# A change to a kernel

A Trainium2 kernel in raw Bass. Each change is traced through the code before it is run; then its result is given, and at the end why.

## The inputs

From the reference program:

~~~python
kernel_name = 'mk_gnn_preln_d4_gnn_r8_f8f24a'
~~~

The reference program's inputs, by name, type and shape:

~~~text
x: float32 [6250, 64]
src: int32 [206250]
dst: int32 [206250]
edge_attr_5: float32 [206250, 5]
edge_attr_64: float32 [206250, 64]
edge_weight: float32 [206250]
L0_gnn_W1: float32 [64, 64]
L0_gnn_b1: float32 [64]
L0_gnn_W2: float32 [64, 64]
L0_gnn_b2: float32 [64]
L0_gnn_W3: float32 [64, 64]
L0_gnn_b3: float32 [64]
L1_gnn_W1: float32 [64, 64]
L1_gnn_b1: float32 [64]
L1_gnn_W2: float32 [64, 64]
L1_gnn_b2: float32 [64]
L2_gnn_Wh: float32 [64, 64]
L2_gnn_bh: float32 [64]
L2_gnn_Wm: float32 [64, 64]
L2_gnn_bm: float32 [64]
L2_gnn_We: float32 [192, 64]
L2_gnn_be: float32 [64]
L2_gnn_Wl: float32 [64, 64]
L2_gnn_r1_W1: float32 [64, 64]
L2_gnn_r1_b1: float32 [64]
L2_gnn_r1_W2: float32 [64, 64]
L2_gnn_r1_b2: float32 [64]
L2_gnn_r2_W1: float32 [64, 64]
L2_gnn_r2_b1: float32 [64]
L2_gnn_r2_W2: float32 [64, 64]
L2_gnn_r2_b2: float32 [64]
L2_gnn_r3_W1: float32 [64, 64]
L2_gnn_r3_b1: float32 [64]
L2_gnn_r3_W2: float32 [64, 64]
L2_gnn_r3_b2: float32 [64]
L3_gnn_W_lin: float32 [64, 128]
L3_gnn_b_lin: float32 [128]
L3_gnn_W_edge: float32 [5, 128]
L3_gnn_b_edge: float32 [128]
L3_gnn_att: float32 [1, 2, 128]
L3_gnn_bias: float32 [64]
~~~

## The kernel

This version passes the check below. Parts that the changes do not touch are left out, as marked.

~~~python
from contextlib import ExitStack
import concourse.bass as bass
from concourse import mybir
F32 = mybir.dt.float32
BF16 = mybir.dt.bfloat16
F16 = mybir.dt.float16
I32 = mybir.dt.int32
ALU = mybir.AluOpType
ACT = mybir.ActivationFunctionType
AX = mybir.AxisListType
P = 128
D = 64
N = 6250
E = 206250
NH = -(-N // P)
NP = NH * P
LAST = N - (NH - 1) * P
U = 8
BC = 96
NB = -(-E // (P * BC))
CE = NB * BC
EP = CE * P
EI = CE // (2 * U)
PAIR = 2 * P
TMAX = (E + NH * (PAIR - 1)) // P
TT = -(-TMAX // (2 * U)) * 2 * U
TI = TT // (2 * U)
TX = TT + 2 * U
SLOTS = TT * P
PAD_LO = 200.0
RW = 72
RD = 2
NB5 = 5
HEADS = 2
LN_EPS = 1e-5
SLOPE = 0.2
BIG = 1e30
CH = 4
CHUNKS = [(c, min(CH, NH - c)) for c in range(0, NH, CH)]
NCH = len(CHUNKS)
LA = HEADS * D + HEADS * NB5 + HEADS
LAS = 160
TQ = TT // 4
PAIRS = U // 2
HI_BITS = 6
assert NH <= 1 << HI_BITS and PAIRS * HI_BITS <= 24 and TQ <= 512
PW = HEADS * D + 2 * HEADS
TAIL = LA - HEADS * D
MS, ND = 256, 512
NBS, NBD = -(-NP // MS), -(-NP // ND)
NCELL = NBS * NBD
K1 = NCELL + 1
UT = 2
NU = -(-((E + NCELL * UT * P) // (UT * P)) // 4) * 4
NUB = -(-(NU + 1) // P)
NT = NU * UT
ASLOTS = NT * P
BLK = MS // P * ND
PAD_S = 300.0
DIG = 3
assert BC % (2 * U) == 0 and BC + DIG <= P
BIGPOS = float(1 << 26)
PART = 5
FULL = NBD - 1
TAILS = [(0, 0, 13), (0, 13, 12), (1, 0, 13), (1, 13, 11)]
PARTS = FULL * PART + len(TAILS)
LASTSUB = (NP - FULL * ND) // P
assert LASTSUB == 1 and NH == 2 * NBS - 1
assert NBS == PART * 5 and FULL % 4 == 0 and PARTS % 4 == 0
TR_L2, TR_MEAN, TR_BACK, TR_ATT, TR_TAIL = 5, 6, 7, 8, 9
EV_PQ, EV_ATT, EV_TAIL = 5, 7, 8
class Chain:
    def __init__(self, eng, sem):
        self.eng, self.sem, self.n, self.base = eng, sem, 0, None
    def __call__(self, ins):
        ins.then_inc(self.sem, 1)
        self.n += 1
        self.eng.wait_ge(self.sem, self.n if self.base is None else self.base + self.n)
def build(nc, a, out):
    ctx = ExitStack()
    with ctx:
        def sb(name, shape, dt=F32):
            return ctx.enter_context(nc.sbuf_tensor(name, shape, dt))
        def sem(name):
            return ctx.enter_context(nc.semaphore(name))
        rec_a = nc.dram_tensor("rec_a", (ASLOTS, RD), F32).ap()
        unit_cell = nc.dram_tensor("unit_cell", (P, NUB), F32).ap()
        adj = nc.dram_tensor("adj", (NCELL + 4, P, BLK), F32).ap()
        rec_src = nc.dram_tensor("rec_src", (SLOTS, RW), F32).ap()
        q_table = [nc.dram_tensor(f"q_table{k}", (NP, D), F32).ap() for k in range(2)]
        aj_table = nc.dram_tensor("aj_table", (NP, HEADS), F32).ap()
        h_table = nc.dram_tensor("h_table", (NP, HEADS * D), F32).ap()
# ... lines 93 to 107 left out
        cell_cols = arena[:, 10 * CE:11 * CE + U]
        tmp_i = col(11, I32)
        pos_a = col(1, I32)
# ... lines 111 to 124 left out
        FT = [arena[0:D, n * NP:(n + 1) * NP] for n in range(3)]
# ... lines 126 to 144 left out
        unit_no = sb("unit_no", [P, NUB])
        cell_u = sb("cell_u", [P, NUB])
        iota16 = sb("iota16", [P, ND], F16)
        tri16 = sb("tri16", [P, P], F16)
        start_pos = sb("start_pos", [1, K1])
        pos16 = sb("pos16", [P, 2 * U])
        pos16_i = sb("pos16_i", [P, 2 * U], I32)
        pos16_p = sb("pos16_p", [P, 2 * U], I32)
        one_col = sb("one_col", [P, 2 * BC - 1], BF16)
        earlier = sb("earlier", [P, BC], BF16)
        degree = [sb(f"degree{k}", [P, NH]) for k in range(2)]
        hist_sb = sb("hist_sb", [NH, P])
# ... lines 157 to 161 left out
        acc = sb("acc", [P, NH, D])
# ... lines 163 to 170 left out
        onehot = sb("onehot", [P, 2, U, P])
        onehot_t = sb("onehot_t", [P, U * P])
        attr_t = sb("attr_t", [D, U * P])
        pay = sb("pay", [P, 2, U, RW])
        a5 = sb("a5", [P, 2, U, NB5])
        gat_flat = gat[:].rearrange("p q u d -> p (q u d)")
        oh_flat = onehot[:].rearrange("p q u l -> p (q u l)")
        oh16 = onehot[:].rearrange("p q u l -> p (q u l)").bitcast(BF16)
        bh_hi = oh16[:, 0:2 * U * NH].rearrange("p (q u h) -> p q u h", q=2, u=U)
        bh_lo = oh16[:, 2 * U * P:4 * U * P].rearrange("p (q u l) -> p q u l", q=2, u=U)
        zero_bf = sb("zero_bf", [P, ND // P * D], BF16)
        tile_iota = oh_flat[:, 0:TT]
        junk = [onehot_t[:, n * ND:n * ND + K1] for n in range(2)]
        hT = attr_t[:].rearrange("d (q n) -> d q n", q=2)
        tail_t = onehot_t[0:TAIL, :].rearrange("d (q n) -> d q n", q=2)
        zed, msg = [gat[:, q].rearrange("p u d -> p (u d)")[:, U * D:2 * U * D].rearrange("p (u d) -> p u d", u=U)
                    for q in range(2)]
        row_of = lambda n, dt=F32: hs[:].rearrange("p h d -> p (h d)")[0:1, 1024 + n * K1:1024 + (n + 1) * K1].bitcast(dt)
        h16 = h[:].rearrange("p h d -> p (h d)").bitcast(BF16)
        counts = h16[:, 0:NB * K1].rearrange("p (b k) -> p b k", b=NB)
        gat16 = gat_flat.bitcast(BF16)
        block_cnt = hs[:].rearrange("p h d -> p (h d)")[0:NB, 1024 + 5 * K1:1024 + 6 * K1]
        digits = gat16[0:NB, 0:DIG * K1].rearrange("p (g k) -> p g k", g=DIG)
        base_i = gat_flat[0:NB, 2 * K1:3 * K1].bitcast(I32)
        part_i = gat_flat[0:NB, 3 * K1:4 * K1].bitcast(I32)
        acc16 = acc[:].rearrange("p h d -> p (h d)").bitcast(F16)
        cell_oh = acc16[:, 0:2 * U * K1].rearrange("p (q j k) -> p q j k", q=2, j=U)
        s_oh = acc16[:, 0:2 * UT * MS].rearrange("p (q t s) -> p q t s", q=2, t=UT)
        d_oh = acc16[:, 2 * UT * MS:2 * UT * (MS + ND)].rearrange("p (q t s) -> p q t s", q=2, t=UT)
        stage = [gat_flat[:, 0:BLK], gat_flat[:, BLK:2 * BLK], oh_flat[:, 0:BLK], oh_flat[:, BLK:2 * BLK]]
        masked = hs[:].rearrange("p h d -> p (h d)")[:, 0:HEADS * U * P].rearrange("p (h u l) -> p h u l", h=HEADS, u=U)
        penalty = acc[:].rearrange("p h d -> p (h d)")[:, 0:U * P].rearrange("p (u l) -> p u l", u=U)
# ... lines 203 to 205 left out
        bank = [ctx.enter_context(nc.psum_tensor(f"bank{n}", [P, 512], F32)) for n in range(8)]
        w_conv = [sb(f"w_conv{k}", [D, D]) for k in range(5)]
        b_conv = [sb(f"b_conv{k}", [P, D]) for k in range(5)]
        CONVS = ["L0_gnn_W1", "L0_gnn_W2", "L0_gnn_W3", "L1_gnn_W1", "L1_gnn_W2"]
        MLPS = ["h", "r1_1", "r1_2", "m", "r2_1", "r2_2", "r3_1", "r3_2"]
# ... lines 211 to 266 left out
        v_coh = sem("v_coh")
        p_rk = sem("p_rk")
        v_sel = sem("v_sel")
# ... lines 270 to 297 left out
        PASSES = (5, 6, 7, 8)
# ... lines 299 to 312 left out
        W_LOADS = 2 * len(CONVS) + 2 * len(MLPS) + 14
        def hold(eng, s, value):
            eng.wait_ge(s, value)
            eng.sem_inc(s_passed, 1)
        def run_ahead(eng, ahead, now, after=None):
            def group(i, q, more=True):
                now(i, q)
                if more:
                    ahead(i + q, 1 - q)
                if after:
                    after(i, q)
# ... lines 324 to 329 left out
        def buckets(eng, t, i, q):
            word = eng.value_load(hi_row[t][0:1, bass.ds(i * 2 + q, 1)], min_val=0, max_val=(1 << 24) - 1)
            return [nc.s_assert_within((word >> (HI_BITS * p)) & ((1 << HI_BITS) - 1), 0, NH - 1,
                                       skip_runtime_bounds_check_because="the chip packed bucket numbers below NH")
                    for p in range(PAIRS)]
        block = ctx.enter_context(nc.Block())
        def nodes_rows(t):
            return t.rearrange("(h l) d -> l h d", l=P)
        @block.sync
        def _(sp):
# ... lines 340 to 345 left out
            sp.wait_ge(s_fillable, 2)
            sp.dma_start(rec_a.rearrange("(p t) r -> p t r", p=P), tab_a[:, 0:NT, :]).then_inc(s_filled, 16)
            sp.dma_start(rec_src.rearrange("(p g u) r -> p g (u r)", p=P, u=U),
                         pay[:, 0].rearrange("p u r -> p (u r)").unsqueeze(1).to_broadcast([P, TT // U, U * RW]))\
                .then_inc(s_filled, 16)
            sp.wait_ge(v_digits, 1)
            for g in range(DIG):
                sp.dma_start(counts[BC + g:BC + g + 1, :, :].rearrange("o b k -> o (b k)"), digits[:, g, :]).then_inc(d_digits, 16)
            sp.wait_ge(v_cellu, 1)
            sp.dma_start(unit_cell, cell_u[:]).then_inc(d_cellu, 16)
# ... lines 356 to 358 left out
            for q in range(2):
                sp.wait_ge(d_scat[0][q], EI * 16 * U)
            sp.dma_start(tab_a[:, 0:NT, :], rec_a.rearrange("(p t) r -> p t r", p=P)).then_inc(d_taba, 16)
            sp.wait_ge(v_target, 1)
            for r in range(4):
# ... lines 364 to 375 left out
            for k in range(5):
# ... lines 377 to 383 left out
                for n, (half, s0, m) in enumerate(TAILS):
                    sp.wait_ge(e_part, k * PARTS + FULL * PART + n + 1)
                    sp.dma_start(tail_ring[n][:, 0:m], by_dst[:, FULL, s0:s0 + m, half * ND:half * ND + P]).then_inc(d_adj[n], 16)
            def store_table(stage_, table, tile):
                sp.wait_ge(n_ev, NCH * (stage_ + 1))
                sp.dma_start(nodes_rows(table), tile).then_inc(d_table, 16)
            rec = rec_src.rearrange("(p t) r -> p t r", p=P)
            def load_pay(k, i, q):
                sp.dma_start(pay[:, q], rec[:, bass.ds(i * (2 * U) + q * U, U), :]).then_inc(d_pay[k][q], 16)
            def load_all_pay(k):
                if k:
                    sp.wait_ge(e_out[4 + k], 2 * TI)
                for q in range(2):
                    load_pay(k, 0, q)
                with sp.Fori(1, TI) as i:
                    for q in range(2):
                        sp.wait_ge(e_out[5 + k], i * 2 + (q - 1))
                        load_pay(k, i, q)
# ... lines 402 to 414 left out
        def _(pool):
# ... lines 416 to 418 left out
            nc.gpsimd.iota(iota_lo[:], [[1, P]], base=0, channel_multiplier=0,
                           allow_small_or_imprecise_dtypes=True).then_inc(s_const, 1)
            nc.gpsimd.iota(iota_hi[:], [[1, NH]], base=0, channel_multiplier=0,
                           allow_small_or_imprecise_dtypes=True).then_inc(s_const, 1)
            nc.gpsimd.iota(iota16[:], [[1, ND]], base=0, channel_multiplier=0,
                           allow_small_or_imprecise_dtypes=True).then_inc(s_const, 1)
            nc.gpsimd.iota(unit_no[:], [[1, NUB]], base=0, channel_multiplier=NUB,
                           allow_small_or_imprecise_dtypes=True).then_inc(s_const, 1)
            pool.wait_ge(s_const, 6)
            nc.gpsimd.affine_select(out=ident[:], in_=ident[:], compare_op=ALU.not_equal, fill=1.0,
                                    base=0, pattern=[[-1, P]], channel_multiplier=1).then_inc(s_const, 1)
            nc.gpsimd.affine_select(out=tri[:], in_=ones[:], compare_op=ALU.is_gt, fill=0.0,
                                    base=0, pattern=[[1, P]], channel_multiplier=-1).then_inc(s_const, 1)
            pool.wait_ge(p_blocks, 1)
            nc.gpsimd.iota(tile_iota, [[1, TT]], base=0, channel_multiplier=0,
                           allow_small_or_imprecise_dtypes=True).then_inc(s_tiles, 1)
            pool.wait_ge(s_filled, 32)
            for key, table in ((0, rec_a), (1, rec_src)):
                with pool.Fori(0, EI) as i:
                    for q in range(2):
                        hold(pool, a_ring[key], i * 2 + (q + 1))
                        for u in range(U):
                            src = gat64[q][:, u, 0:RD] if key == 0 else pay[:, q, u, :]
                            nc.gpsimd.indirect_dma_start(
                                table, bass.IndirectOffsetOnAxis(ring_i[:, q, u:u + 1], 0), src, None,
                                bounds_check=(SLOTS if key else ASLOTS) - 1, oob_is_err=False).then_inc(d_scat[key][q], 16)
                for q in range(2):
                    pool.wait_ge(d_scat[key][q], EI * 16 * U)
            def gather_pass(k, table, tables_stored, rows):
                pool.wait_ge(d_table, tables_stored)
                with pool.Fori(0, TI) as i:
                    for q in range(2):
                        hold(pool, e_idx[k], i * 2 + (q + 1))
                        for u in range(U):
                            nc.gpsimd.indirect_dma_start(
                                rows[q][:, u, :], None, table,
                                bass.IndirectOffsetOnAxis(ring_i[:, q, u:u + 1], 0)).then_inc(d_gat[k][q], 16)
# ... lines 456 to 460 left out
        def _(act):
            def load(dst, src):
                act.dma_start(dst, src).then_inc(s_w, 16)
                loads[0] += 1
# ... lines 465 to 490 left out
            def fill_pair(i, q):
                cols = bass.ds(i * (2 * U) + q * U, U)
                act.copy(ring_i[:, q, :], pos_a[:, cols])
                act.copy(gat64[q][:, :, 0], s_in[:, cols])
                act.copy(gat64[q][:, :, 1], d_in[:, cols]).then_inc(a_ring[0], 1)
            def fill_pairs():
                act.wait_ge(v_posa, 1)
                for q in range(2):
                    fill_pair(0, q)
                with act.Fori(1, EI) as i:
                    hold(act, v_posa, i + 1)
                    for q in range(2):
                        hold(act, d_scat[0][q], i * (16 * U))
                        fill_pair(i, q)
            at64 = a["edge_attr_64"].rearrange("(p c) d -> p c d", p=P)
            at5 = a["edge_attr_5"].rearrange("(p c) d -> p c d", p=P)
            def load_attr(i, q):
                g = i * (2 * U) + q * U
                act.dma_start(pay[:, q, :, 8:RW], at64[:, bass.ds(g, U), :]).then_inc(d_attr[q], 16)
                act.dma_start(a5[:, q], at5[:, bass.ds(g, U), :]).then_inc(d_attr[q], 16)
            def fill_record(i, q):
                cols = bass.ds(i * (2 * U) + q * U, U)
                act.copy(ring_i[:, q, :], pos_i[1][:, cols])
                act.copy(pay[:, q, :, 0], key_f0[:, cols])
                act.copy(pay[:, q, :, 1], lo_f[1][:, cols])
                act.copy(pay[:, q, :, 2:2 + NB5], a5[:, q]).then_inc(a_ring[1], 1)
# ... lines 517 to 531 left out
            def root(n):
                act.wait_ge(dve_ln, n + 1)
                act.activation(stat[:], stat2[:], ACT.Sqrt).then_inc(act_ln, 1)
            def node_copies(tr, ev, dst, rows):
                for c, (_, n) in enumerate(CHUNKS):
                    act.wait_ge(n_tr, NCH * tr + c + 1)
                    if c >= 2:
                        act.wait_ge(n_mm, NCH * ev + c - 1)
                    act.copy(dst[0:rows, c % 2, 0:n * P], bank[c % 2][0:rows, 0:n * P]).then_inc(n_cp, 1)
            with act.Fori(0, NB) as b:
                hold(act, p_cnt, b * (BC // U) + (BC // U + 2))
                act.copy(counts[0:BC, bass.ds(b, 1), :], bank[0][0:BC, 0:K1].unsqueeze(1)).then_inc(a_cnt, 1)
            fill_pairs()
            root(0)
# ... lines 546 to 557 left out
            def layer_act(j, m, dst):
                for c, (c0_, n) in enumerate(CHUNKS):
                    act.wait_ge(f_mm, NCH * j + c + 1)
                    act.activation(dst[:, c0_ * P:(c0_ + n) * P], bank[2 + c % 2][0:D, 0:n * P], ACT.Silu,
                                   bias=b_mlp[m][:, 0:1]).then_inc(f_act, 1)
            def propagate_act(k):
                def copies(i, q):
                    hold(act, e_tr[k], i * 2 + (q + 1))
                    for b in range(2):
                        act.copy(onehot_t[:, b * 512:(b + 1) * 512], bank[b][:])
                        last = act.copy(attr_t[:, b * 512:(b + 1) * 512], bank[2 + b][0:D, :])
                    last.then_inc(e_cp[k], 1)
                def silu(i, q):
                    hold(act, e_z[k], i * 2 + (q + 1))
                    act.activation(msg[:], zed[:], ACT.Silu).then_inc(e_fn[k], 1)
                run_ahead(act, copies, silu)
# ... lines 574 to 585 left out
            with act.Fori(0, TI) as i:
                for q in range(2):
                    hold(act, e_tr[2], i * 2 + (q + 1))
                    act.copy(onehot_t[:, 0:512], bank[0][:])
                    act.copy(onehot_t[:, 512:1024], bank[1][:]).then_inc(e_cp[2], 1)
            def copies(i, q):
                hold(act, e_tr[3], i * 2 + (q + 1))
                act.copy(onehot_t[:, 0:512], bank[0][:])
                act.copy(onehot_t[:, 512:1024], bank[1][:]).then_inc(e_cp[3], 1)
            def exps(i, q):
                hold(act, e_z[3], i * 2 + (q + 1))
                act.activation(ex[:], sc6[:], ACT.Exp).then_inc(e_fn[3], 1)
# ... lines 598 to 600 left out
        def _(pe):
            mm = nc.tensor.matmul
            pe.wait_ge(s_const, 8)
            pe.sem_inc(a_cnt, 1)
            with pe.Fori(0, NB) as b:
                pe.wait_ge(a_cnt, b + 1)
                for g in range(BC // U):
                    pe.wait_ge(v_chot, b * (BC // U) + (g + 1))
                    for j in range(U):
                        c = g * U + j
                        last = mm(bank[0][0:BC, 0:K1], one_col[:, BC - 1 - c:2 * BC - 1 - c], cell_oh[:, g % 2, j, :],
                                  start=c == 0, stop=c == BC - 1)
                    last.then_inc(p_cnt, 1)
            pe.wait_ge(a_cnt, NB + 1)
            for b in range(NB):
                last = mm(bank[1][0:NB, 0:K1], one_col[0:BC, BC - 1 - b:BC - 1 - b + NB], counts[0:BC, b, :],
                          start=b == 0, stop=b == NB - 1)
            last.then_inc(p_blocks, 1)
            pe.wait_ge(v_blocks, 1)
            mm(bank[2][0:1, 0:K1], ones[0:NB, 0:1], block_cnt, start=True, stop=True).then_inc(p_total, 1)
            pe.wait_ge(v_start, 1)
            mm(bank[3][0:NB, 0:K1], tri[0:NB, 0:NB], block_cnt, start=True, stop=False)
            mm(bank[3][0:NB, 0:K1], ones[0:1, 0:NB], start_pos[:], start=False, stop=True).then_inc(p_bases, 1)
            pe.wait_ge(d_digits, 16 * DIG)
            with pe.Fori(0, NB) as b:
                for c in range(BC):
                    j, q = c % U, c // U % 2
                    pe.wait_ge(v_coh, b * BC + (c + 1))
                    pe.wait_ge(v_sel, b * BC + (c + 1))
                    mm(bank[j][:, 0:K1], tri16[:], cell_oh[:, q, j, :], start=True, stop=False)
                    mm(bank[j][:, 0:K1], earlier[0:BC + DIG, c:c + 1].to_broadcast([BC + DIG, P]),
                       counts[0:BC + DIG, bass.ds(b, 1), :].rearrange("p o k -> p (o k)"), start=False, stop=True).then_inc(p_rk, 1)
            pe.wait_ge(v_sel, CE + U)
            for key in (1,):
                pe.wait_ge(v_l[2 * key], NH)
                mm(bank[0][:, 0:NH], tri[:], cnt[:], start=True, stop=True)
                mm(bank[1][:, 0:NH], ones[:], cnt[:], start=True, stop=True).then_inc(p_base, 1)
                pe.wait_ge(v_base, 1)
                for j in range(4):
                    last = mm(bank[2 + j][0:1, 0:TQ], not_first[0:NH, :], tile_ge[0:NH, j * TQ:(j + 1) * TQ],
                              start=True, stop=True)
                last.then_inc(p_hi, 1)
            for key in range(2):
                mm(bank[6][0:NH, 0:P], zero_bf[:, 0:NH], zero_bf[:, 0:P], start=True, stop=False)
                with pe.Fori(0, EI) as i:
                    for q in range(2):
                        g = i * 2 + (q + 2 * EI * key)
                        pe.wait_ge(v_oh, g + 1)
                        for u in range(U):
                            last = mm(bank[6][0:NH, 0:P], bh_hi[:, q, u, :], bh_lo[:, q, u, :],
                                      start=False, stop=False)
                        last.then_inc(p_hist, 1)
                mm(bank[6][0:NH, 0:P], zero_bf[:, 0:NH], zero_bf[:, 0:P], start=False, stop=True)\
                    .then_inc(p_hist_end, 1)
                pe.wait_ge(v_hist, key + 1)
                nc.tensor.transpose(bank[7][:, 0:NH], hist_sb[:], ident[0:NH, 0:NH]).then_inc(p_deg, 1)
            mm(bank[0][:, 0:K1], ones[0:1, :], start_u[:], start=True, stop=True).then_inc(p_units, 1)
            pe.wait_ge(s_w, 16 * W_LOADS)
            def transposes(tr, wait_h, src=h, width=D):
                def chunk(c):
                    c0_, n = CHUNKS[c]
                    if c == 0:
                        pe.wait_ge(v_h, wait_h)
                    if c >= 2:
                        pe.wait_ge(n_cp, NCH * tr + c - 1)
                    for j in range(n):
                        last = nc.tensor.transpose(bank[c % 2][0:width, j * P:(j + 1) * P], src[:, c0_ + j, :], ident[:])
                    last.then_inc(n_tr, 1)
                return chunk
# ... lines 670 to 685 left out
            def conv(k):
                def tile(slot, cell, half, b):
                    return a_ring4[slot][:, cell, half * ND + b * P:half * ND + (b + 1) * P]
                with pe.Fori(0, FULL // 4) as i:
                    for c in range(4):
# ... lines 691 to 693 left out
                        for n in range(c * PART, (c + 1) * PART):
# ... lines 695 to 701 left out
                            if n < (c + 1) * PART - 1:
                                last.then_inc(e_part, 1)
                        mm(sums, zero_bf[:, 0:P], zero_bf[:], start=False, stop=True).then_inc(e_part, 1)
                pe.wait_ge(v_chunk, k * NBD + FULL + 1)
                for n, (half, s0, cells) in enumerate(TAILS):
# ... lines 707 to 711 left out
            def build_adjacency():
                with pe.Fori(0, NU // 2) as i:
                    for q in range(2):
                        pe.wait_ge(v_uoh, i * 2 + (q + 1))
                        pe.wait_ge(v_unit, i * 2 + (q + 1))
                        for half in range(2):
                            for t in range(UT):
                                last = mm(bank[2 * q + half][:, 0:ND], s_oh[:, q, t, half * P:(half + 1) * P], d_oh[:, q, t, :],
                                          start=t == 0, stop=t == UT - 1)
                        last.then_inc(p_unit, 1)
# ... lines 722 to 733 left out
            def layer_pe(j, m, src, ready, value):
                pe.wait_ge(ready, value)
                for c, (c0_, n) in enumerate(CHUNKS):
                    if c >= 2:
                        pe.wait_ge(f_act, NCH * j + c - 1)
                    mm(bank[2 + c % 2][0:D, 0:n * P], w_mlp[m][:], src[:, c0_ * P:(c0_ + n) * P],
                       start=True, stop=True).then_inc(f_mm, 1)
            def propagate(k):
                e = 5 + k
                def transposed(i, q):
                    pe.wait_ge(e_oh[e], i * 2 + (q + 1))
                    pe.wait_ge(d_pay[k][q], i * 16 + 16)
                    for u in range(U):
                        nc.tensor.transpose(bank[u // 4][:, u % 4 * P:(u % 4 + 1) * P], onehot[:, q, u, :], ident[:])
                        last = nc.tensor.transpose(bank[2 + u // 4][0:D, u % 4 * P:(u % 4 + 1) * P],
                                                   pay[:, q, u, 8:RW], ident[:])
                    last.then_inc(e_tr[k], 1)
                def products(i, q):
                    his = buckets(pe, 1, i, q)
                    pe.wait_ge(e_cp[k], i * 2 + (q + 1))
                    for u in range(U):
                        at = attr_t[:, u * P:(u + 1) * P]
                        mm(bank[5][:, u * D:(u + 1) * D], at, w_ew[:, D:2 * D], start=True, stop=True)
                        mm(bank[4][:, u * D:(u + 1) * D], at, w_ew[:, 0:D], start=True, stop=False)
                        last = mm(bank[4][:, u * D:(u + 1) * D], onehot_t[:, u * P:(u + 1) * P],
                                  hs_flat[:, bass.ds(his[u // 2] * D, D)], start=False, stop=True)
                    last.then_inc(e_mm[k], 1)
                def sums(i, q):
                    pe.wait_ge(e_msg[k], i * 2 + (q + 1))
                    for u in range(U):
                        last = mm(bank[6 + q][:, u // 2 * D:(u // 2 + 1) * D], onehot[:, q, u, :], msg[:, u, :],
                                  start=u % 2 == 0, stop=u % 2 == 1)
                    last.then_inc(e_out[e], 1)
                run_ahead(pe, transposed, products, sums)
            def ft(c, j):
                return FT[1][:, (c * CH + j) * P:(c * CH + j + 1) * P]
# ... lines 770 to 795 left out
            def onehot_transposes(k, q):
                for u in range(U):
                    last = nc.tensor.transpose(bank[u // 4][:, u % 4 * P:(u % 4 + 1) * P], onehot[:, q, u, :], ident[:])
                last.then_inc(e_tr[k], 1)
            def look_up(k, i, q, table):
                his = buckets(pe, 1, i, q)
                pe.wait_ge(e_cp[k], i * 2 + (q + 1))
                for u in range(U):
                    last = mm(bank[7][:, u * HEADS:(u + 1) * HEADS], onehot_t[:, u * P:(u + 1) * P],
                              table[:, bass.ds(his[u // 2] * HEADS, HEADS)], start=True, stop=True)
                last.then_inc(e_mm[k], 1)
            def score_transposes(i, q):
                pe.wait_ge(e_oh[7], i * 2 + (q + 1))
                onehot_transposes(2, q)
            def masked_transposes(i, q):
                pe.wait_ge(e_msg[2], i * 2 + (q + 1))
                for u in range(U):
                    for hd in range(HEADS):
                        o = (2 * hd + u % 2) * P
                        last = nc.tensor.transpose(bank[2 + u // 2][:, o:o + P], masked[:, hd, u, :], ident[:])
                last.then_inc(e_out[7], 1)
            run_ahead(pe, score_transposes, lambda i, q: look_up(2, i, q, ai_tab), masked_transposes)
            def sum_transposes(i, q):
                pe.wait_ge(e_oh[8], i * 2 + (q + 1))
                onehot_transposes(3, q)
            def weighted_sums(i, q):
                pe.wait_ge(e_msg[3], i * 2 + (q + 1))
                for u in range(U):
                    o = u // 2 % 2 * LAS
                    last = mm(bank[2 + u // 4][:, o:o + LA], onehot[:, q, u, :], wrow[:, u, :],
                              start=u % 2 == 0, stop=u % 2 == 1)
                last.then_inc(e_out[8], 1)
# ... lines 828 to 832 left out
        def _(dve):
            v = nc.vector
            do = Chain(dve, v_ch)
            def wide(ap, width):
                return ap.unsqueeze(2).to_broadcast([P, ap.shape[1], width])
            do(v.memset(tab_a[:, :, 1], 0.0))
            v.memset(tab_a[:, :, 0], PAD_S).then_inc(s_fillable, 1)
# ... lines 840 to 852 left out
            for key, shift, blk, inside in ((1, 8, s_blk, s_in), (0, 9, d_blk, d_in)):
                do(v.tensor_scalar(tmp_i, key_i[key], shift, None, ALU.arith_shift_right))
                do(v.tensor_copy(blk, tmp_i))
                do(v.tensor_scalar(tmp_i, key_i[key], (1 << shift) - 1, None, ALU.bitwise_and))
                do(v.tensor_copy(inside, tmp_i))
            do(v.scalar_tensor_tensor(cell_f, s_blk, float(NBD), d_blk, ALU.mult, ALU.add))
            do(v.tensor_scalar(cell_f, cell_f, float(NCELL), None, ALU.min))
            do(v.tensor_copy(tri16[:], tri[:]))
            do(v.memset(one_col[:], 0.0))
            do(v.memset(one_col[:, BC - 1:BC], 1.0))
            do(v.tensor_copy(earlier[:], tri[:, 0:BC]))
            do(v.memset(earlier[BC:BC + DIG, :], 1.0))
            def cell_hot(b, g, s):
                for j in range(U):
                    v.tensor_scalar(cell_oh[:, g % 2, j, :], iota16[:, 0:K1], cell_cols[:, bass.ds(b * BC + (g * U + j), 1)],
                                    None, ALU.is_equal).then_inc(s, 1)
            def rank_cells():
                dve.sem_inc(p_cnt, 2)
                with dve.Fori(0, NB) as b:
                    for g in range(BC // U):
                        dve.wait_ge(p_cnt, b * (BC // U) + (g + 1))
                        for j in range(U):
                            last = v.tensor_scalar(cell_oh[:, g % 2, j, :], iota16[:, 0:K1],
                                                   cell_f[:, bass.ds(b * BC + (g * U + j), 1)], None, ALU.is_equal)
                        last.then_inc(v_chot, 1)
                dve.wait_ge(p_blocks, 1)
                v.tensor_copy(block_cnt, bank[1][0:NB, 0:K1]).then_inc(v_blocks, 1)
                total, n_units, units_f, units_inc, zero_row = row_of(0), row_of(1, I32), row_of(2), row_of(3), row_of(4)
                do(v.memset(zero_row, 0.0))
                dve.wait_ge(p_total, 1)
                do(v.tensor_scalar(total, bank[2][0:1, 0:K1], float(UT * P - 1), None, ALU.add))
                do(v.tensor_copy(n_units, total))
                do(v.tensor_scalar(n_units, n_units, 8, None, ALU.arith_shift_right))
                do(v.tensor_scalar(units_f, n_units, 1.0, None, ALU.max))
                do(v.tensor_tensor_scan(units_inc, units_f, zero_row, 0.0, ALU.add, ALU.add))
                do(v.tensor_tensor(start_u[:], units_inc, units_f, ALU.subtract))
                do(v.memset(start_pos[:], BIGPOS))
                v.tensor_scalar(start_pos[:, 0:NCELL], start_u[:, 0:NCELL], float(UT * P), None, ALU.mult).then_inc(v_start, 1)
                dve.wait_ge(p_bases, 1)
                do(v.tensor_copy(base_i, bank[3][0:NB, 0:K1]))
                do(v.tensor_scalar(part_i, base_i, 255, None, ALU.bitwise_and))
                do(v.tensor_copy(digits[:, 0, :], part_i))
                do(v.tensor_scalar(base_i, base_i, 8, None, ALU.arith_shift_right))
                do(v.tensor_scalar(part_i, base_i, 255, None, ALU.bitwise_and))
                do(v.tensor_scalar(digits[:, 1, :], part_i, 256.0, None, ALU.mult))
                do(v.tensor_scalar(base_i, base_i, 8, None, ALU.arith_shift_right))
                v.tensor_scalar(digits[:, 2, :], base_i, 65536.0, None, ALU.mult).then_inc(v_digits, 1)
                def select(b, g):
                    for j in range(U):
                        c = g * U + j
                        dve.wait_ge(p_rk, b * BC + (c + 1))
                        dve.wait_ge(v_sel, b * BC + (c + U - 1))
                        v.tensor_tensor_reduce(junk[j % 2], bank[j][:, 0:K1], cell_oh[:, g % 2, j, :], 1.0, 0.0,
                                               ALU.mult, ALU.add, accum_out=pos16[:, c % (2 * U):c % (2 * U) + 1])\
                            .then_inc(v_sel, 1)
                def places(b, g):
                    dve.wait_ge(v_sel, b * BC + (g * U + 2 * U))
                    steps(v.tensor_copy(pos16_i[:], pos16[:]))
                    steps(v.tensor_scalar(pos16_p[:], pos16_i[:], P - 1, None, ALU.bitwise_and))
                    steps(v.tensor_scalar(pos16_i[:], pos16_i[:], 7, None, ALU.arith_shift_right))
                    v.scalar_tensor_tensor(pos_a[:, bass.ds(b * BC + (g - 1) * U, 2 * U)], pos16_p[:], float(NT), pos16_i[:],
                                           ALU.mult, ALU.add).then_inc(v_posa, 1)
                dve.sem_inc(v_sel, U)
                steps = Chain(dve, v_l[0])
                cell_hot(0, 0, v_coh)
                with dve.Fori(0, NB) as b:
                    steps.base, steps.n = b * (BC // U // 2 * 3), 0
                    for g in range(BC // U):
                        dve.wait_ge(v_sel, b * BC + (g * U + U))
                        cell_hot(b, g + 1, v_coh)
                        select(b, g)
                        if g % 2:
                            places(b, g)
            def rank(key):
                steps = Chain(dve, v_l[2 * key])
                with dve.Fori(0, NH) as b:
                    steps.base, steps.n = b, 0
                    steps(v.tensor_scalar(scan, hi_f[key], iota_hi[:, bass.ds(b, 1)], 0.0, ALU.is_equal, ALU.add,
                                          accum_out=cnt[:, bass.ds(b, 1)]))
                dve.wait_ge(p_base, 1)
                before, total = bank[0][:, 0:NH], bank[1][:, 0:NH]
                do(v.tensor_scalar(tiles_f[:], total, float(PAIR - 1), None, ALU.add))
                do(v.tensor_copy(tiles_i[:], tiles_f[:]))
                do(v.tensor_scalar(tiles_i[:], tiles_i[:], 8, None, ALU.arith_shift_right))
                do(v.tensor_scalar(tiles_f[:], tiles_i[:], 2.0, None, ALU.mult))
                do(v.tensor_tensor_scan(tiles_inc[:], tiles_f[:], zeros_nh[:], 0.0, ALU.add, ALU.add))
                do(v.tensor_tensor(first_tile[:], tiles_inc[:], tiles_f[:], ALU.subtract))
                do(v.scalar_tensor_tensor(start[:], first_tile[:], float(P), before, ALU.mult, ALU.add))
                do(v.tensor_scalar(start[:], start[:], -1.0, None, ALU.add))
                dve.wait_ge(s_tiles, 1)
                do(v.tensor_tensor(diag[0:NH, :], first_tile[0:NH, :], ident[0:NH, 0:NH], ALU.mult))
                do(v.tensor_reduce(bcol[0:NH, :], diag[0:NH, :], AX.X, ALU.add))
                v.tensor_scalar(tile_ge[0:NH, :], tile_iota[0:NH, :], bcol[0:NH, 0:1], None, ALU.is_ge)\
                    .then_inc(v_base, 1)
                dve.wait_ge(p_hi, 1)
                for j in range(4):
                    do(v.tensor_copy(hi_scratch[:, j * TQ:(j + 1) * TQ], bank[2 + j][0:1, 0:TQ]))
                by_group = hi_scratch.rearrange("o (g u) -> o g u", u=U)
                word = by_group[:, :, U - 1]
                for p in range(PAIRS - 2, -1, -1):
                    do(v.scalar_tensor_tensor(word, word, float(1 << HI_BITS), by_group[:, :, 2 * p], ALU.mult, ALU.add))
                do(v.tensor_copy(hi_row[key][:], word))
                do(v.memset(zeros, 0.0))
                do(v.memset(pos_f, float(P * P * TT)))
                steps = Chain(dve, v_l[2 * key + 1])
                with dve.Fori(0, NH) as b:
                    steps.base, steps.n = b * 3, 0
                    steps(v.tensor_scalar(mask, hi_f[key], iota_hi[:, bass.ds(b, 1)], None, ALU.is_equal))
                    steps(v.tensor_tensor_scan(scan, mask, zeros, start[:, bass.ds(b, 1)], ALU.add, ALU.add))
                    dve.sem_inc(s_passed, 1)
                    steps(v.copy_predicated(pos_f, mask, scan))
                do(v.tensor_copy(mask, pos_f))
                do(v.tensor_scalar(scan.bitcast(I32), mask, P - 1, None, ALU.bitwise_and))
                do(v.tensor_scalar(mask, mask, 7, None, ALU.arith_shift_right))
                v.scalar_tensor_tensor(pos_i[key], scan.bitcast(I32), float(TT), mask, ALU.mult, ALU.add)\
                    .then_inc(v_pos, 1)
            rank_cells()
            rank(1)
            def histogram(key):
                base = 2 * EI * key
                def group(i, q):
                    cols = bass.ds(i * (2 * U) + q * U, U)
                    v.tensor_tensor(bh_hi[:, q], iota_hi[:].unsqueeze(1).to_broadcast([P, U, NH]),
                                    wide(hi_f[key][:, cols], NH), ALU.is_equal)
                    v.tensor_tensor(bh_lo[:, q], iota_lo[:].unsqueeze(1).to_broadcast([P, U, P]),
                                    wide(lo_f[key][:, cols], P), ALU.is_equal).then_inc(v_oh, 1)
                for q in range(2):
                    if base:
                        dve.wait_ge(p_hist, base + q - 1)
                    group(0, q)
                with dve.Fori(1, EI) as i:
                    for q in range(2):
                        dve.wait_ge(p_hist, i * 2 + (base + q - 1))
                        group(i, q)
                dve.wait_ge(p_hist_end, key + 1)
                v.tensor_copy(hist_sb[:], bank[6][0:NH, 0:P]).then_inc(v_hist, 1)
                dve.wait_ge(p_deg, key + 1)
                do(v.tensor_copy(degree[key][:], bank[7][:, 0:NH]))
            def map_units():
                dve.wait_ge(p_units, 1)
                for b in range(NUB):
                    do(v.tensor_scalar(junk[0][:, 0:NCELL], bank[0][:, 0:NCELL], unit_no[:, b:b + 1], 0.0, ALU.is_le, ALU.add,
                                       accum_out=cell_u[:, b:b + 1]))
                v.tensor_scalar(cell_u[:], cell_u[:], -1.0, None, ALU.add).then_inc(v_cellu, 1)
                dve.wait_ge(d_cellu, 32)
                do(v.memset(not_new[:, 0:1], 0.0))
                do(v.tensor_tensor(not_new[:, 1:NU], cell_bc[:, 1:NU], cell_bc[:, 0:NU - 1], ALU.is_equal))
                do(v.memset(cell_bc[0:1, NU:NU + 1], -1.0))
                for r in range(4):
                    do(v.memset(trash[:, 0:NU].rearrange("o (g r) -> o g r", r=4)[:, :, r], float(NCELL + r)))
                do(v.tensor_tensor(goes[:, 0:NU], cell_bc[0:1, 0:NU], cell_bc[0:1, 1:NU + 1], ALU.not_equal))
                do(v.tensor_tensor(cell_bc[0:1, 0:NU], cell_bc[0:1, 0:NU], trash[:, 0:NU], ALU.subtract))
                do(v.tensor_tensor(cell_bc[0:1, 0:NU], cell_bc[0:1, 0:NU], goes[:, 0:NU], ALU.mult))
                do(v.tensor_tensor(cell_bc[0:1, 0:NU], cell_bc[0:1, 0:NU], trash[:, 0:NU], ALU.add))
                v.tensor_copy(target[:, 0:NU], cell_bc[0:1, 0:NU]).then_inc(v_target, 1)
# ... lines 1008 to 1015 left out
            def norm_relu(n):
                do(v.tensor_reduce(stat[:], x[:], AX.X, ALU.add))
                do(v.tensor_scalar(stat[:], stat[:], 1.0 / D, None, ALU.mult))
                do(v.tensor_tensor(h[:], x[:], wide(stat[:], D), ALU.subtract))
                do(v.tensor_tensor(acc[:], h[:], h[:], ALU.mult))
                do(v.tensor_reduce(stat2[:], acc[:], AX.X, ALU.add))
                v.tensor_scalar(stat2[:], stat2[:], 1.0 / D, LN_EPS, ALU.mult, ALU.add).then_inc(dve_ln, 1)
                dve.wait_ge(act_ln, n + 2)
                do(v.reciprocal(stat2[:], stat[:]))
                do(v.tensor_tensor(h[:], h[:], wide(stat2[:], D), ALU.mult))
                v.tensor_scalar(h[:], h[:], 0.0, None, ALU.max).then_inc(v_h, 1)
            def feed_indices(k, t, i, q):
                g = i * (2 * U) + q * U
                v.tensor_copy(ring_i[:, q, :], tabs[t][:, bass.ds(g, U), 0]).then_inc(e_idx[k], 1)
            def feed_onehot(k, t, i, q):
                g = i * (2 * U) + q * U
                v.tensor_tensor(onehot[:, q], iota_lo[:].unsqueeze(1).to_broadcast([P, U, P]),
                                wide(tabs[t][:, bass.ds(g, U), 1], P), ALU.is_equal).then_inc(e_oh[k], 1)
            def edge_pass(k, t, sums, width, product=None):
                for q in range(2):
# ... lines 1036 to 1070 left out
            def unit_hot(i, r):
                q = r % 2
                for t in range(UT):
                    v.tensor_scalar(s_oh[:, q, t, :], iota16[:, 0:MS], tab_a[:, bass.ds(i * (4 * UT) + (r * UT + t), 1), 0],
                                    None, ALU.is_equal)
                    last = v.tensor_scalar(d_oh[:, q, t, :], iota16[:], tab_a[:, bass.ds(i * (4 * UT) + (r * UT + t), 1), 1],
                                           None, ALU.is_equal)
                last.then_inc(v_uoh, 1)
# ... lines 1079 to 1144 left out
                def product(i, q):
                    g = i * 2 + q
                    dve.wait_ge(d_gat[5 + k][q], i * (16 * U) + 16 * U)
                    dve.wait_ge(e_mm[k], g + 1)
                    v.tensor_tensor(zed, bank[4][:].rearrange("p (u d) -> p u d", d=D), gat64[q], ALU.add)\
                        .then_inc(e_z[k], 1)
                    dve.wait_ge(e_fn[k], g + 1)
                    v.tensor_tensor(msg, msg, bank[5][:].rearrange("p (u d) -> p u d", d=D), ALU.mult)\
                        .then_inc(e_msg[k], 1)
                edge_pass(5 + k, 1, (acc_flat, psum_rows), D, product)
            def residual(j, n, other):
                for c, (c0_, m) in enumerate(CHUNKS):
                    dve.wait_ge(f_act, NCH * j + c + 1)
                    cols = slice(c0_ * P, (c0_ + m) * P)
                    v.tensor_tensor(FT[1][:, cols], FT[1][:, cols], other[:, cols], ALU.add).then_inc(f_res, 1)
# ... lines 1160 to 1187 left out
            SC = 8
# ... lines 1189 to 1227 left out
            ST = 3
# ... lines 1229 to 1266 left out
            dve.wait_ge(n_ev, NCH * (EV_TAIL + 1))
            v.tensor_tensor(x[:], x[:], bias_bc[:].unsqueeze(1).to_broadcast([P, NH, D]), ALU.add).then_inc(v_h, 1)
def kernel(**inputs):
    import numpy as np
# ... lines 1271 to 1274 left out
    for name, value in inputs.items():
# ... lines 1276 to 1283 left out
        aps[name] = nc.dram_tensor("in_" + name, v.shape, mybir.dt.from_np(v.dtype), kind="ExternalInput").ap()
    out = nc.dram_tensor("out", (N, D), F32, kind="ExternalOutput").ap()
# ... lines 1286 to 1288 left out
~~~

## The check

Each version is built for the chip and then run in the instruction-level simulator with its race detector on. The run must end, and the outputs must be finite and agree with the reference within bounds. A version can fail by a data race, a semaphore race, a deadlock, NaN or inf, wrong values, a read of memory that it has not written, or a refusal by the build. The simulator fills memory that was never written with NaN and refuses most reads of bytes that still belong to an earlier tile.

## Change 1, to the kernel above

~~~diff
--- before.py
+++ after.py
@@ -58,6 +58,7 @@
 BLK = MS // P * ND
 PAD_S = 300.0
 DIG = 3
+QUAD = 4
 assert BC % (2 * U) == 0 and BC + DIG <= P
 BIGPOS = float(1 << 26)
 PART = 5
@@ -180,7 +181,9 @@
         bh_lo = oh16[:, 2 * U * P:4 * U * P].rearrange("p (q u l) -> p q u l", q=2, u=U)
         zero_bf = sb("zero_bf", [P, ND // P * D], BF16)
         tile_iota = oh_flat[:, 0:TT]
-        junk = [onehot_t[:, n * ND:n * ND + K1] for n in range(2)]
+        junk = [onehot_t[:].bitcast(BF16)[:, n * K1:(n + 1) * K1] for n in range(6)]
+        junk += [gat_flat[:, 512:1024].bitcast(BF16)[:, n * K1:(n + 1) * K1] for n in range(2)]
+        le_out = onehot_t[:, 0:NCELL]
         hT = attr_t[:].rearrange("d (q n) -> d q n", q=2)
         tail_t = onehot_t[0:TAIL, :].rearrange("d (q n) -> d q n", q=2)
         zed, msg = [gat[:, q].rearrange("p u d -> p (u d)")[:, U * D:2 * U * D].rearrange("p (u d) -> p u d", u=U)
@@ -623,14 +626,20 @@
             mm(bank[3][0:NB, 0:K1], ones[0:1, 0:NB], start_pos[:], start=False, stop=True).then_inc(p_bases, 1)
             pe.wait_ge(d_digits, 16 * DIG)
             with pe.Fori(0, NB) as b:
-                for c in range(BC):
-                    j, q = c % U, c // U % 2
-                    pe.wait_ge(v_coh, b * BC + (c + 1))
-                    pe.wait_ge(v_sel, b * BC + (c + 1))
-                    mm(bank[j][:, 0:K1], tri16[:], cell_oh[:, q, j, :], start=True, stop=False)
-                    mm(bank[j][:, 0:K1], earlier[0:BC + DIG, c:c + 1].to_broadcast([BC + DIG, P]),
-                       counts[0:BC + DIG, bass.ds(b, 1), :].rearrange("p o k -> p (o k)"), start=False, stop=True).then_inc(p_rk, 1)
-            pe.wait_ge(v_sel, CE + U)
+                with pe.Fori(0, BC // (2 * U)) as n:
+                    for c in range(2 * U):
+                        j, q = c % U, c // U
+                        if j == 0:
+                            pe.wait_ge(v_coh, b * (BC // U) + n * 2 + (q + 1))
+                        if c % QUAD == 0:
+                            pe.wait_ge(v_sel, b * (BC // QUAD) + n * (2 * U // QUAD) + (c // QUAD + 1))
+                        mm(bank[j][:, 0:K1], tri16[:], cell_oh[:, q, j, :], start=True, stop=False)
+                        last = mm(bank[j][:, 0:K1],
+                                  earlier[0:BC + DIG, bass.ds(n * (2 * U) + c, 1)].to_broadcast([BC + DIG, P]),
+                                  counts[0:BC + DIG, bass.ds(b, 1), :].rearrange("p o k -> p (o k)"), start=False, stop=True)
+                        if c % QUAD == QUAD - 1:
+                            last.then_inc(p_rk, 1)
+            pe.wait_ge(v_sel, CE // QUAD + 2)
             for key in (1,):
                 pe.wait_ge(v_l[2 * key], NH)
                 mm(bank[0][:, 0:NH], tri[:], cnt[:], start=True, stop=True)
@@ -862,10 +871,11 @@
             do(v.memset(one_col[:, BC - 1:BC], 1.0))
             do(v.tensor_copy(earlier[:], tri[:, 0:BC]))
             do(v.memset(earlier[BC:BC + DIG, :], 1.0))
-            def cell_hot(b, g, s):
+            def cell_hot(b, n, q):
                 for j in range(U):
-                    v.tensor_scalar(cell_oh[:, g % 2, j, :], iota16[:, 0:K1], cell_cols[:, bass.ds(b * BC + (g * U + j), 1)],
-                                    None, ALU.is_equal).then_inc(s, 1)
+                    last = v.tensor_scalar(cell_oh[:, q % 2, j, :], iota16[:, 0:K1],
+                                           cell_cols[:, bass.ds(b * BC + n * (2 * U) + (q * U + j), 1)], None, ALU.is_equal)
+                last.then_inc(v_coh, 1)
             def rank_cells():
                 dve.sem_inc(p_cnt, 2)
                 with dve.Fori(0, NB) as b:
@@ -897,32 +907,34 @@
                 do(v.tensor_scalar(digits[:, 1, :], part_i, 256.0, None, ALU.mult))
                 do(v.tensor_scalar(base_i, base_i, 8, None, ALU.arith_shift_right))
                 v.tensor_scalar(digits[:, 2, :], base_i, 65536.0, None, ALU.mult).then_inc(v_digits, 1)
-                def select(b, g):
+                def select(b, n, q):
                     for j in range(U):
-                        c = g * U + j
-                        dve.wait_ge(p_rk, b * BC + (c + 1))
-                        dve.wait_ge(v_sel, b * BC + (c + U - 1))
-                        v.tensor_tensor_reduce(junk[j % 2], bank[j][:, 0:K1], cell_oh[:, g % 2, j, :], 1.0, 0.0,
-                                               ALU.mult, ALU.add, accum_out=pos16[:, c % (2 * U):c % (2 * U) + 1])\
-                            .then_inc(v_sel, 1)
-                def places(b, g):
-                    dve.wait_ge(v_sel, b * BC + (g * U + 2 * U))
+                        quad = b * (BC // QUAD) + n * (2 * U // QUAD) + ((q * U + j) // QUAD + 1)
+                        if j % QUAD == 0:
+                            dve.wait_ge(p_rk, quad)
+                            dve.wait_ge(v_sel, quad)
+                        last = v.tensor_tensor_reduce(junk[j], bank[j][:, 0:K1], cell_oh[:, q, j, :], 1.0, 0.0, ALU.mult, ALU.add,
+                                                      accum_out=pos16[:, q * U + j:q * U + j + 1])
+                        if j % QUAD == QUAD - 1:
+                            last.then_inc(v_sel, 1)
+                def places(b, n):
+                    dve.wait_ge(v_sel, b * (BC // QUAD) + n * (2 * U // QUAD) + (2 * U // QUAD + 2))
                     steps(v.tensor_copy(pos16_i[:], pos16[:]))
                     steps(v.tensor_scalar(pos16_p[:], pos16_i[:], P - 1, None, ALU.bitwise_and))
                     steps(v.tensor_scalar(pos16_i[:], pos16_i[:], 7, None, ALU.arith_shift_right))
-                    v.scalar_tensor_tensor(pos_a[:, bass.ds(b * BC + (g - 1) * U, 2 * U)], pos16_p[:], float(NT), pos16_i[:],
+                    v.scalar_tensor_tensor(pos_a[:, bass.ds(b * BC + n * (2 * U), 2 * U)], pos16_p[:], float(NT), pos16_i[:],
                                            ALU.mult, ALU.add).then_inc(v_posa, 1)
-                dve.sem_inc(v_sel, U)
+                dve.sem_inc(v_sel, 2)
                 steps = Chain(dve, v_l[0])
-                cell_hot(0, 0, v_coh)
+                cell_hot(0, 0, 0)
                 with dve.Fori(0, NB) as b:
-                    steps.base, steps.n = b * (BC // U // 2 * 3), 0
-                    for g in range(BC // U):
-                        dve.wait_ge(v_sel, b * BC + (g * U + U))
-                        cell_hot(b, g + 1, v_coh)
-                        select(b, g)
-                        if g % 2:
-                            places(b, g)
+                    with dve.Fori(0, BC // (2 * U)) as n:
+                        steps.base, steps.n = b * (BC // (2 * U) * 3) + n * 3, 0
+                        for q in range(2):
+                            dve.wait_ge(v_sel, b * (BC // QUAD) + n * (2 * U // QUAD) + (q * U // QUAD + 2))
+                            cell_hot(b, n, q + 1)
+                            select(b, n, q)
+                        places(b, n)
             def rank(key):
                 steps = Chain(dve, v_l[2 * key])
                 with dve.Fori(0, NH) as b:
@@ -991,7 +1003,7 @@
             def map_units():
                 dve.wait_ge(p_units, 1)
                 for b in range(NUB):
-                    do(v.tensor_scalar(junk[0][:, 0:NCELL], bank[0][:, 0:NCELL], unit_no[:, b:b + 1], 0.0, ALU.is_le, ALU.add,
+                    do(v.tensor_scalar(le_out, bank[0][:, 0:NCELL], unit_no[:, b:b + 1], 0.0, ALU.is_le, ALU.add,
                                        accum_out=cell_u[:, b:b + 1]))
                 v.tensor_scalar(cell_u[:], cell_u[:], -1.0, None, ALU.add).then_inc(v_cellu, 1)
                 dve.wait_ge(d_cellu, 32)
~~~

### Trace

1. The diff, hunk by hunk.
 - Constant `QUAD = 4`.
 - `junk` becomes eight BF16 rows: six in `onehot_t`, two in `gat_flat[:, 512:1024]`. New `le_out = onehot_t[:, 0:NCELL]`.
 - PE ranking loop: 96 unrolled columns become `Fori(0, BC // (2 * U))` over 16 columns. `v_coh` counts groups of 8; `v_sel` and `p_rk` count quads. The stationary slice of `earlier` becomes dynamic. The final wait is `CE // QUAD + 2`.
 - `cell_hot(b, n, q)`: one `v_coh` increment per 8 instructions.
 - `select`, `places`, the seed `sem_inc(v_sel, 2)`, the nested DVE loop and the `steps.base` formula.
 - `map_units` writes `le_out`.

2. Constants. NB = ceil(206250/12288) = 17, CE = 1632, EI = 102. NBS = 25, NBD = 13, NCELL = 325, K1 = 326. Each b holds 12 groups, 24 quads and 6 trips of n. Let G = 12b + 2n + q, and number quads from 1 as Q, so group G holds quads 2G+1 and 2G+2.

3. Do the junk rows fit? `onehot_t` is [P, 1024] F32, or 2048 BF16; six rows use 1956. The gat part has 1024 BF16 and two rows use 652, that is floats 512 to 837. Row starts are multiples of 652 bytes, aligned for BF16. No SBUF is added.

4. Who else holds those gat bytes? `digits` takes 978 BF16, floats 0 to 488, below 512. `base_i` is floats 652 to 977 and does overlap `junk[6]` and `junk[7]`. Its last reader is the `digits[:, 2, :]` instruction, which increments `v_digits`. SP waits for that before the digit DMAs, PE waits `d_digits` 48, and `select` waits `p_rk`, so no junk write comes earlier. ACT's `fill_pair` writes `gat64[q]`, whose definition is left out. `product` reads `gat64[q]` and writes `zed` at floats 512 to 1023 of the same buffer while gathers run ahead, which fits `gat64[0]` lying below 512. The printed lines show no overlap.

5. `onehot_t` columns 326 to 511 and 838 to 977 are newly written. Apart from `junk`, printed users of `onehot_t` are `le_out`, the ACT copies, `tail_t` and the PE reads of later passes, all after ranking. `tile_iota` lives in `onehot`, another buffer. No printed line uses those columns during ranking.

6. Does BF16 junk damage the positions? The output row is never read. The result is `accum_out=pos16[...]`, and `pos16` is F32. The Trainium skill's VectorE page gives fp32 internal computation. The row's values reach 2^26 plus a rank, finite in BF16. The input in PSUM is one operand only; `cell_oh` is in SBUF. The output is in SBUF, so the PSUM narrow-write rule does not apply. Whether the builder objects to a narrow elementwise output beside an F32 accumulator is not shown; the accumulation itself is not low precision.

7. PE against `v_coh`. `cell_hot(0, 0, 0)` gives 1, and trip G builds group G+1, giving G+2. PE waits `b * 12 + n * 2 + (q + 1)` = G+1. G=0: 1. b=3, n=2, q=1: G=41, wait 42, given in trip 40. Last, G=203: wait 204, given in trip 202. One increment on the eighth instruction covers the group, since the PSUM page states that VectorE's queue is strict FIFO.

8. PE against `v_sel`. Seed 2, plus one per quad selected. PE quad Q waits Q, so quads up to Q−2 are selected. Quad Q writes banks 0–3 or 4–7, the set last read by quad Q−2. Q=1 and 2 pass on the seed. Could PE write a bank that DVE is reading? While DVE selects quad Q−1 it reads the other four banks. Before Q=1, banks 1, 2 and 3 were read under `v_blocks` and the `do` chain before the seed and `v_digits`; bank 0 was read by ACT under `a_cnt`. The conflict question closes with the seed and these waits.

9. `select` against `p_rk`. The value at j=0 is 24b+4n+2q+1, at j=4 one more. PE increments at c=3, 7, 11, 15, hence 4 per n and 408 in all. The matmul page says MATMULs complete in program order, so the last one covers the quad. The RAW on `cell_oh` written by DVE itself is closed through `v_coh` → PE → `p_rk`.

10. Junk and accumulator reuse. Quad Q writes the junk rows of quad Q−2; `dve.wait_ge(v_sel, quad)` demands 2+(Q−2), precisely that quad. `pos16` columns repeat every four quads, and `places` sits between. `places` waits 24b+4n+6, equal to seed 2 plus 24b+4n+4 quads, so all 16 columns are complete. Its first copy is waited on through `steps` before the next selects overwrite `pos16`. The last instruction reads `pos16_i` and `pos16_p`; the next `places` overwrites them only after four later quads on the same FIFO have signalled.

11. Reuse of `cell_oh`. Trip G overwrites half (G+1)%2, read by PE and DVE in group G−1. The wait is 24b+4n+2q+2 = 2G+2, so all 2G earlier quads are selected. Each selection waited for `p_rk`, so PE is finished too. G=0 passes at 2. For q=1, `(q + 1) % 2` is 0 and the columns are n*16+16+j, the next trip's first group. Last: 1536+80+16+7 = 1639, inside the CE+U = 1640 columns of `cell_cols`, a bound the earlier loop reached as well by its g+1 = 12.

12. Is there a cycle? DVE trip G needs quads 2G selected, builds G+1, then needs PE quads 2G+1 and 2G+2. PE needs group G built and quads 2G−1 and 2G selected. All are earlier work. The closing `pe.wait_ge(v_sel, CE // QUAD + 2)` asks 410 = 408+2, reached exactly.

13. The `steps` chain: three waits per n, base `b * 18 + n * 3`. b=0,n=1: 4, 5, 6. Last: 16*18+15+3 = 306 = 102*3. The key-1 chains use `v_l[2]` and `v_l[3]`. `v_posa` is still one per 16 columns, 102 in all, matching ACT's `i + 1`. The `pos_a` slice b*96+n*16 matches ACT's columns.

14. The dynamic `earlier` slice: n*16+c reaches 80+15 = 95, below BC = 96, with the same rows 0..98. It is a BF16 operand with 2-byte alignment, legal for TensorE. Both operands stay within 128 partitions and use the same broadcast shape as before.

15. `le_out` has the shape and F32 type of the old `junk[0][:, 0:NCELL]`. Selects are long complete through the final `places` wait, and each trip is chained by `do`. Nothing reads it.

16. Weighing. Every count moves by quads consistently, and sequencing closes for first, middle and last trips. The riskiest new access is the eight-row junk reuse with the overlap on `base_i`; `dve.wait_ge(v_sel, quad)` and the `v_digits`–`d_digits`–`p_rk` path close it. The remaining doubt is the BF16 elementwise output beside the F32 accumulator, and the unseen users of scratch. The forecast is a pass.

Verdict before the run: it passes the check (chance of passing: 86 in 100).

### Result

The version passed the check. It also gave the right result on a Trainium2 chip.

## Why change 1 passed

A near version failed with a data race:

~~~text
RaceCondition: Single-core race (core 0)
WRITE(acc) without proper synchronization with prior op READ(acc) which is DVE instruction #1698, but this WRITE is only synchronized with DVE instructions through #1689.
Prior Instruction I-11489 : DVE TENSOR_TENSOR_REDUCE wait:S[v_sel]>=R[DVE_tmp_11485] out=[dt.bfloat16@onehot_t_set:[[2048, 128], [1, 326]], dt.float32@pos16_set:[[16, 128], [1, 1]]] in=[dt.float32@bank0_set:[[512, 128], [1, 326]], dt.float16@acc_set:[[6272, 128], [1, 326]], 0, 1] isa_opcode=174 verify=True op_name=TENSOR_TENSOR_REDUCE rd1_en=True subdim=0 shape=CustomDveShape.TTSS imm2=0.0 row=1 perf_max=0 stateful=False 
[cut]
~~~

From that version to this one:

~~~diff
--- before.py
+++ after.py
@@ -932,4 +932,5 @@
                         steps.base, steps.n = b * (BC // (2 * U) * 3) + n * 3, 0
                         for q in range(2):
+                            dve.wait_ge(v_sel, b * (BC // QUAD) + n * (2 * U // QUAD) + (q * U // QUAD + 2))
                             cell_hot(b, n, q + 1)
                             select(b, n, q)
~~~

The tightest place is the reuse of `cell_oh`. In group G = 12b + 2n + q, `cell_hot(b, n, q + 1)` overwrites the half that group G−1's reduces read. The line before it waits for `b * (BC // QUAD) + n * (2 * U // QUAD) + (q * U // QUAD + 2)`, which is 2G + 2: the seed of 2 plus all 2G quads of the earlier groups. Each of those reduces followed a `p_rk` wait, so PE's reads are finished too.

The near version lacks only this wait. For q = 0 after the first trip, `places` has already waited for every earlier quad. For q = 1, the last `v_sel` wait in `select` is met without either quad of the group just selected. The message fits: a WRITE of `acc`, which holds `cell_oh`, is unordered with a DVE TENSOR_TENSOR_REDUCE reading `bank0` and `acc`. That reader is a j = 0 reduce. The writer is not named; likely it is the `cell_hot` for q = 1 in the first trip, with #1689 likely the last instruction of `cell_hot(0, 0, 0)`.

The deciding rule comes from the message: a DVE write needs synchronization with an earlier DVE read, though the skill page calls VectorE's queue strict FIFO. Whether the near version would go wrong on a chip was not run.

The trace in hindsight. The forecast was right. Step 11 decided it: it recounts the wait as 2G + 2 and ties it to both readers of `cell_oh`; the near version races on DVE's own reads.

Step 16 is false in "Every count moves by quads consistently": `v_sel` and `p_rk` count quads, while `v_coh` counts groups of 8 and `v_posa` counts blocks of 16 columns, as steps 7 and 13 had it. It also names "the eight-row junk reuse" as riskiest; the line the near version lacks guards `cell_oh`, while the junk rows keep their own `dve.wait_ge(v_sel, quad)`.

Step 4 rested on the left-out definition of `gat64`, and step 6 left open whether the builder takes a BF16 output beside an F32 accumulator. The result settles both for this kernel: it was built, passed, and was right on the chip.

To carry over. When per-instruction semaphore counts are coarsened to groups, recount, for each reused buffer half, the wait that stands before its overwrite, even when reader and writer are both on DVE, because this race detector does not accept queue order for that pair.
